# A change to a kernel

A Trainium2 kernel in raw Bass. Each change is traced through the code before it is run; then its result is given, and at the end why.

## The inputs

The reference program's inputs, by name, type and shape:

~~~text
x: float32 [16, 128, 128]
ctx_1024: float32 [16, 128, 128]
L0_xattn_igate_w: float32 [8, 384]
L0_xattn_igate_b: float32 [8]
L0_xattn_fgate_w: float32 [8, 384]
L0_xattn_fgate_b: float32 [8]
L0_xattn_ln_scale: float32 [128]
L0_ffn_k0: bool [256, 512]
L0_ffn_k1: bool [512, 512]
L0_ffn_k2: bool [512, 128]
L0_ffn_s0: float32 []
L0_ffn_s1: float32 []
L0_ffn_s2: float32 []
~~~

## The kernel

This version passes the check below. Parts that the changes do not touch are left out, as marked.

~~~python
from contextlib import ExitStack
import concourse.bass as bass
from concourse import mybir
F32 = mybir.dt.float32
F16 = mybir.dt.float16
BF16 = mybir.dt.bfloat16
U8 = mybir.dt.uint8
ALU = mybir.AluOpType
ACT = mybir.ActivationFunctionType
B, S, D = 16, 128, 128
NH = 8
DH = D // NH
GB = 4
NG = B // GB
FG = 2
NF = B // FG
FFN_LAG = 5
F = 512
FT = F // 128
FU = 2
ACT_HEADS = 2
FB = 3
LAST = 2 * FT // FU
VW = 32
ONE = DH
TOK = FG * S
XR = 3 * GB
LN_EPS = 1e-5
EPS = 1e-6
LOWEST = -3.0e38
DIRECT = GB
QT = 4
QH = NH // QT
NEVER = 1e30
QK_SCALE = 1.0 / DH ** 0.5
X2_SCALE = 2.0 ** 12
W0_SCALE = 2.0 ** -4
W1_SCALE = 2.0 ** -9
OUT_SCALE = 8.0 / (X2_SCALE * W0_SCALE * W1_SCALE)
def ffn_of_slot(n):
    f, r = divmod(n - FFN_LAG, FG)
    early, late = (([(f - 1, 3)], [(f, 0), (f, 1)]), ([(f - 1, LAST)], [(f, 2)]))[r]
    return tuple([(i, m) for i, m in part if 0 <= i < NF] for part in (early, late))
Y, Z = NF - 2, NF - 1
TAIL = [(Y - 2, LAST), (Y - 1, 2), (Y - 1, 3), (Y, 0), (Y, 1), (Y - 1, LAST), (Y, 2), (Y, 3), (Z, 0), (Z, 1), (Y, LAST), (Z, 2)]
SUMS = [at for n in range(B) for part in ffn_of_slot(n) for at in part] + TAIL
HIDDEN_SUMS = [at for at in SUMS if at[1] < LAST]
def opens_pair(n):
    return (n - FFN_LAG) % FG == 0 and 0 <= n - FFN_LAG < B
def sums_to(f, m):
    return SUMS.index((f, m)) + 1
def hidden_to(f, m):
    return HIDDEN_SUMS.index((f, m)) + 1
def xattn_ffn(nc, x, ctx_in, igate_w, igate_b, fgate_w, fgate_b, ln_scale, k0, k1, k2, s0, s1, s2, running_max, out):
    with ExitStack() as stack:
        def sb(name, shape, dt=F32):
            return stack.enter_context(nc.sbuf_tensor(name, shape, dt))
        def ps(name, shape, dt=F32):
            return stack.enter_context(nc.psum_tensor(name, shape, dt))
        def sem(name):
            return stack.enter_context(nc.semaphore(name))
        ident = sb("ident", [128, 128])
        ident16 = sb("ident16", [128, 128], F16)
        gate_rows = sb("gate_rows", [2 * NH, 3 * D])
        wq = sb("wq", [128, 2, VW])
        wkv = sb("wkv", [128, 2, VW])
        bias_in = sb("bias_in", [NH, 2])
        gate_b = sb("gate_b", [128, 3])
# ... lines 69 to 81 left out
        cs_in = sb("cs_in", [128, B, D])
        vals = sb("vals", [128, 2, GB, NH, VW])
        xn = sb("xn", [128, 2 * GB, D])
        st_q = sb("st_q", [128, GB, 6])
        mv_q = sb("mv_q", [128, GB, 2])
        ve_q = sb("ve_q", [128, GB])
        rs_q = sb("rs_q", [128, GB])
        qcT = sb("qcT", [128, 3, GB, 2, S])
        q_heads = sb("q_heads", [128, 2, GB, QH, S])
        f_drop = sb("f_drop", [128, S])
        f_abs = sb("f_abs", [128, S])
        f_exp = sb("f_exp", [128, S])
        f_ln = sb("f_ln", [128, S])
        cumf = sb("cumf", [128, S])
        a_row = sb("a_row", [128, S])
        max_row = sb("max_row", [128, 2, S])
        m_row = sb("m_row", [128, S])
        aT = sb("aT", [128, 3, GB, VW])
        em = sb("em", [128, 3, GB, VW])
        maxb = sb("maxb", [128, 2, GB, NH, S])
        dmat = sb("dmat", [128, 2, NH, S])
        cmat = sb("cmat", [128, 2, NH, S])
        oT = sb("oT", [128, 2, 2, S])
        den = sb("den", [128, 2, NH])
        hatt = sb("hatt", [128, 2, D])
        st_h = sb("st_h", [128, 2, 6])
        hsc = sb("hsc", [128, 2, D])
        x1 = sb("x1", [128, XR, D])
        st_x = sb("st_x", [128, 2, 6])
        mv_hx = sb("mv_hx", [128, 2, 2, 2])
        ve_hx = sb("ve_hx", [128, 2, 2])
# ... lines 113 to 121 left out
        pF = [ps(f"pF{i}", [128, 2, TOK], F32) for i in range(FB)]
        ctx_loaded = [sem(f"ctx_loaded{g}") for g in range(NG)]
        x_loaded = [sem(f"x_loaded{g}") for g in range(NG)]
        gatew_loaded = sem("gatew_loaded")
        ffnw_loaded = sem("ffnw_loaded")
# ... lines 127 to 141 left out
        vals_ready = sem("vals_ready")
        turned = sem("turned")
        turned_out = sem("turned_out")
        gates_ready = sem("gates_ready")
        f_ln_ready = sem("f_ln_ready")
        max_ready = sem("max_ready")
        a_ready = sem("a_ready")
        m_ready = sem("m_ready")
        am_turned = sem("am_turned")
        aT_ready = sem("aT_ready")
        am_taken = sem("am_taken")
        am_ready = sem("am_ready")
        max_stored = sem("max_stored")
        masked = sem("masked")
        max_spread = [[sem(f"max_spread{p}{j}") for j in range(GB)] for p in range(2)]
        heads_spread = [sem(f"heads_spread{p}") for p in range(2)]
        scores_ready = sem("scores_ready")
        exp_ready = sem("exp_ready")
        direct_spread = sem("direct_spread")
        direct_read = sem("direct_read")
        c_ready = sem("c_ready")
        pv_ready = sem("pv_ready")
        oT_ready = sem("oT_ready")
        o_turned = sem("o_turned")
        o_read = sem("o_read")
        h_stats = sem("h_stats")
        h_centre = sem("h_centre")
# ... lines 169 to 187 left out
        def group_rows(dram, g):
            return dram[GB * g:GB * (g + 1)].rearrange("b s d -> s b d")
        def ffn_place(f, m):
            if f == Z:
                return pS[:, m + 1].rearrange("p (a h) s -> p a (h s)", h=2)
            return pF[{0: 1, 1: 0, 2: 1, 3: 2, LAST: 2}[m]][:, :]
        def whole(bank):
            return bank[:, :].rearrange("p a (h s) -> p (a h) s", s=S)
        def direct_place(n, h):
            return whole(pF[h // 4])[:, h % 4]
        def turn_place(g, part):
            if g == 1:
                return pS[:, 1 - part]
            return whole(pF[{(0, 1): 1, (0, 0): 2}.get((g, part), 1 - part)])
        def gate_place(g):
            return whole(pF[2])[:, 0:2]
        def am_place(g):
            if g == 0:
                return pO[:, 2:4]
            return whole(pF[2])[:, 2:4]
        def last_place(u):
            return (pS[:, 0, 0:2].rearrange("p h s -> p (h s)"), pF[0][:, 0])[u]
        def last_sums_place(j):
            return (pS[:, 1, 0], pF[1][:, 0, 0:D])[j]
        def x2_turn(f):
            bank = pS[:, 0, 0:2].rearrange("p h s -> p (h s)") if f == Z else pF[0][:, 0]
            return bank.bitcast(F16).rearrange("p (e t) -> p e t", e=2)
        def hidden(f, m, part):
            tile = FU * m % FT
            return (h1 if m < LAST // 2 else h2)[:, f % 2, tile:tile + FU, part]
        def spread_head(queue, g, h):
            queue.dma_start(q_heads[DH * h:DH * (h + 1), g % 2, :, h % QH],
                            qcT[DH * h:DH * (h + 1), g % 3, :, 0]).then_inc(heads_spread[g % 2], 16)
        def store(sp, f):
            sp.wait_ge(out_ready, f + 1)
            sp.dma_start(out[FG * f:FG * (f + 1)].rearrange("b s d -> s b d"),
                         outb[:, f % 2]).then_inc(out_stored[f % 2], 16)
        block = stack.enter_context(nc.Block())
        @block.sync
        def _(sp):
            def load_x(g):
                sp.dma_start(xs[:, GB * g:GB * (g + 1)], group_rows(x, g)).then_inc(x_loaded[g], 16)
            def load_ctx(g):
                sp.dma_start(cs_in[:, GB * g:GB * (g + 1)], group_rows(ctx_in, g)).then_inc(ctx_loaded[g], 16)
            load_x(0)
            for n, bias in enumerate((igate_b, fgate_b)):
                sp.dma_start(bias_in[:, n:n + 1], bias.rearrange("(h a) -> h a", a=1)).then_inc(gatew_loaded, 16)
            load_x(1)
            load_ctx(1)
            for k_dram, k_in in ((k0, k0_in), (k1, k1_in), (k2, k2_in)):
                sp.dma_start(k_in[:, :, :], k_dram.rearrange("(c p) n -> p c n", p=128)).then_inc(ffnw_loaded, 16)
            load_x(2)
            def spread_heads(g):
                sp.wait_ge(q_heads_cleared[g % 2], 1)
                if g >= 2:
                    sp.wait_ge(scores_ready, 2 * GB * (g - 1))
                sp.wait_ge(turned_out, 2 * (g + 1))
                for h in range(ACT_HEADS if g == 0 else 0, NH):
                    spread_head(sp, g, h)
            spread_heads(0)
            load_x(3)
            load_ctx(2)
            load_ctx(3)
            spread_heads(1)
            for g in range(1, NG):
                p = g % 2
                sp.wait_ge(max_ready, g + 1)
                sp.dma_start(running_max[g], max_row[:, p, :]).then_inc(max_stored, 16)
                sp.wait_ge(max_stored, 16 * g)
                if g >= 3:
                    sp.wait_ge(exp_ready, GB * (g - 2))
                for j in range(GB):
                    sp.dma_start(maxb[:, p, j], running_max[g:g + 1, 32 * j:32 * j + NH].broadcast_to(
                        [128, NH, S])).then_inc(max_spread[p][j], 16)
                if g + 1 < NG:
                    spread_heads(g + 1)
            for f in range(Z):
                store(sp, f)
            for j in range(FG):
                sp.wait_ge(out_ready, NF + j)
                sp.dma_start(out[FG * Z + j], outb[:, Z % 2, j]).then_inc(out_stored[Z % 2], 16)
            for p in range(2):
                sp.wait_ge(out_stored[p], 16 * (NF // 2 + p * (FG - 1)))
        @block.tensor
        def _(pe):
            def turn(g, part):
                if part == 1:
                    pe.wait_ge(ctx_loaded[g], 16)
                else:
                    pe.wait_ge(xn_ready, GB * (g + 1))
                if g == 2:
                    pe.wait_ge(direct_read, 2 * DIRECT - part)
                if g == 3:
                    pe.wait_ge(turned_out, 2 * g - part)
                for n in range(GB * g, GB * (g + 1)):
                    last = pe.transpose(turn_place(g, part)[:, n % GB], cs_in[:, n] if part == 1 else xn[:, n % (2 * GB)], ident[:, :])
                last.then_inc(turned, 1)
            def gates(g):
                if g == 0:
                    pe.wait_ge(gatew_ready, 1)
                pe.wait_ge(turned_out, 2 * (g + 1))
                if g >= 2:
                    pe.wait_ge(am_taken, g)
                for n in range(2):
                    for part, w in enumerate((wq, wkv)):
                        for j in range(GB):
                            last = pe.matmul(gate_place(g)[32 * j:32 * j + VW, n], w[:, n, :], qcT[:, g % 3, j, part],
                                             start=(part == 0), stop=(part == 1))
                last.then_inc(gates_ready, 1)
            def turn_a(g):
                pe.wait_ge(a_ready, g + 1)
                if g >= 1:
                    pe.wait_ge(am_taken, g)
                pe.transpose(am_place(g)[:, 0], a_row[:, :], ident[:, :]).then_inc(am_turned, 1)
            def turn_m(g):
                pe.wait_ge(m_ready, g + 1)
                if g == 0:
                    pe.wait_ge(aT_ready, 1)
                pe.transpose(am_place(g)[:, 1], m_row[:, :], ident[:, :]).then_inc(am_turned, 1)
            def bar(n, half):
                if n >= 1:
                    pe.wait_ge(direct_read, 2 * (n - 1) + half + 1)
                pe.matmul(whole(pF[half]), ident_b[:, :], above[:, :].unsqueeze(1).broadcast_to([128, 4, S]),
                          start=True, stop=False)
            def spread_max(n, half):
                pe.wait_ge(max_ready, 1)
                rows = slice(32 * n, 32 * (n + 1))
                for h in range(4 * half, 4 * half + 4):
                    last = pe.matmul(direct_place(n, h), ident[rows, 32 * n + h:32 * n + h + 1].broadcast_to([32, 128]),
                                     max_row[rows, 0], start=False, stop=(h % 4 == 3))
                last.then_inc(direct_spread, 1)
            def bar_and_spread(n, half):
                bar(n, half)
                spread_max(n, half)
            def scores(n):
# ... lines 323 to 327 left out
                for q in range(QT):
                    if n >= 1 and q % 2 == 0:
                        pe.wait_ge(c_ready, 2 * (n - 1) + q // 2 + 1)
                    rows = slice(32 * q, 32 * (q + 1))
                    last = pe.matmul(pS[:, q, 0:QH].rearrange("p h s -> p (h s)"), qcT[rows, g % 3, j, 1],
# ... lines 333 to 335 left out
            def weigh(n):
# ... lines 337 to 341 left out
                for half in range(2):
                    pe.wait_ge(c_ready, 2 * n + half + 1)
                    for i in range(4):
                        h = 4 * half + i
# ... lines 346 to 348 left out
            def turn_o(n):
                pe.wait_ge(oT_ready, n + 1)
                for half in range(2):
                    last = pe.transpose(pO[:, 2 + half], oT[:, n % 2, half], ident[:, :])
                last.then_inc(o_turned, 1)
            def turn_x2(f):
# ... lines 355 to 357 left out
                elif f == Z:
                    pe.wait_ge(c_ready, 2 * B)
                else:
                    pe.wait_ge(ffn_low, hidden_to(f - 1, 1))
# ... lines 362 to 366 left out
            def ffn(f, m):
                if m == 0:
                    if f == 0:
                        pe.wait_ge(turned_out, 8)
                    elif f < Z:
                        pe.wait_ge(ffn_low, hidden_to(f - 1, 2))
                if m == 3:
                    if f == 0:
                        pe.wait_ge(am_taken, NG)
                    elif f < Z:
                        pe.wait_ge(out_ready, f)
                bank = ffn_place(f, m)
                if m == LAST:
                    for j in range(FG):
                        for k in range(FT):
                            if j == 0 and k == 0:
                                pe.wait_ge(ffn_low, hidden_to(f, LAST - 1))
                            for part in range(2):
                                last = pe.matmul(bank[:, 0, D * j:D * (j + 1)], h2[:, f % 2, k, part, S * j:S * (j + 1)],
                                                 w2[:, k], start=(k == 0 and part == 0),
                                                 stop=(k == FT - 1 and part == 1))
                    last.then_inc(ffn_sums, 1)
                    return
                for u in range(FU):
                    tile = (FU * m + u) % FT
                    columns = slice(128 * tile, 128 * (tile + 1))
                    if m < LAST // 2:
                        if m == 0:
                            pe.wait_ge(w02_ready, 2)
                            pe.wait_ge(x2T_ready, f + 1)
                        for part in range(2):
                            last = pe.matmul(bank[:, u], w0[:, columns], x2T[:, f % 2, part],
                                             start=(part == 0), stop=(part == 1))
                    else:
                        pe.wait_ge(w1_ready, 2)
                        for k in range(FT):
                            if u == 0 and k % FU == 0:
                                pe.wait_ge(ffn_low, hidden_to(f, k // FU))
                            for part in range(2):
                                last = pe.matmul(bank[:, u], w1[:, k, columns], h1[:, f % 2, k, part],
                                                 start=(k == 0 and part == 0), stop=(k == FT - 1 and part == 1))
                last.then_inc(ffn_sums, 1)
            def last_hidden():
                for u in range(FU):
                    tile = FU + u
                    if u == 0:
                        pe.wait_ge(x2T_ready, NF)
                    for k in range(FT):
                        for part in range(2):
                            last = pe.matmul(last_place(u), w1[:, k, 128 * tile:128 * (tile + 1)], h1[:, Z % 2, k, part],
                                             start=(k == 0 and part == 0), stop=(k == FT - 1 and part == 1))
                    last.then_inc(last_sums, 1)
            def last_out():
                for k in range(FT):
                    if k == 0:
                        pe.wait_ge(ffn_low, hidden_to(Z, FU))
                    if k >= FU:
                        pe.wait_ge(last_low_ready, k - FU + 1)
                    for j in range(FG):
                        for part in range(2):
                            last = pe.matmul(last_sums_place(j), h2[:, Z % 2, k, part, S * j:S * (j + 1)], w2[:, k],
                                             start=(k == 0 and part == 0), stop=(k == FT - 1 and part == 1))
                        if k == FT - 1:
                            last.then_inc(last_sums, 1)
            def keep_busy(products):
                for _ in range(products):
                    pe.matmul(pS[:, QT - 1, 0], ident[:, :], ident[:, :], start=True, stop=True)
# ... lines 434 to 440 left out
            for j in range(GB):
                last = pe.matmul(pF[0][32 * j:32 * j + VW, 0, 6 * NH:6 * NH + 2], ident[0:NH, 0:VW], bias_in[:, :], start=True, stop=True)
            last.then_inc(gatew_turned, 1)
            turn(0, 1)
# ... lines 445 to 461 left out
            for n in range(B):
# ... lines 463 to 465 left out
                if 0 < n < B:
                    scores(n)
                if n in (5, 7):
                    turn_a((n - 1) // 2)
                    turn_m((n - 1) // 2)
                if n == 3:
                    turn(2, 1)
                if 0 <= n - 1 < B:
                    weigh(n - 1)
                if n == 1:
                    turn_a(1)
                    turn_m(1)
                if n in (1, 2):
                    bar_and_spread(n + 1, 0)
                if n == 3:
                    turn(2, 0)
                if n == 6:
                    gates(3)
                if n == 4:
                    turn(3, 1)
                if opens_pair(n):
                    turn_x2((n - FFN_LAG) // FG)
                if n == 5:
                    turn(3, 0)
                for f, m in early:
                    ffn(f, m)
                if 0 <= n - 1 < B:
                    turn_o(n - 1)
                if n in (1, 2):
                    bar_and_spread(n + 1, 1)
                for f, m in late:
                    ffn(f, m)
            weigh(B - 1)
            ffn(Y - 2, LAST)
            turn_o(B - 1)
            ffn(Y - 1, 2)
            turn_x2(Y)
            ffn(Y - 1, 3)
            ffn(Y, 0)
            ffn(Y, 1)
            ffn(Y - 1, LAST)
# ... lines 507 to 516 left out
        def _(act):
            own = [0]
            def step(ins):
                own[0] += 1
                ins.then_inc(act_own, 1)
                act.wait_ge(act_own, own[0])
            def turn_out(g, part):
                act.wait_ge(turned, 2 * g + 2 - part)
                if g == 3:
                    act.wait_ge(scores_ready, 2 * GB)
                act.copy(qcT[:, g % 3, :, part], turn_place(g, part)).then_inc(turned_out, 1)
            def gate_logs(g):
                act.wait_ge(gates_ready, g + 1)
                if g >= 1:
                    act.wait_ge(a_ready, g)
                step(act.activation(f_abs[:, :], gate_place(g)[:, 1], ACT.Abs, bias=gate_b[:, 1:2]))
                act.activation(f_drop[:, :], gate_place(g)[:, 1], ACT.Relu, bias=gate_b[:, 2:3], scale=-1.0)
                step(act.activation(f_exp[:, :], f_abs[:, :], ACT.Exp, scale=-1.0))
                act.activation(f_ln[:, :], f_exp[:, :], ACT.Ln, bias=1.0).then_inc(f_ln_ready, 1)
            def ffn_weights_1(part):
                act.wait_ge(ffns_ready, 1)
                act.wait_ge(ffnw_loaded, 16 * 3)
                rows = slice(2 * part, 2 * part + 2)
                act.activation(w1[:, rows, :], k1_in[:, rows, :], ACT.Identity, bias=s_work[:, 6:7],
                               scale=s_work[:, 5:6]).then_inc(w1_ready, 1)
            def em_row(g):
                return em[:, g % 3].rearrange("p j h -> p (j h)")
            def take_a(g):
                act.wait_ge(am_turned, 1 if g == 0 else 2 * g + 2)
                act.copy(aT[:, g % 3].rearrange("p j h -> p (j h)"), am_place(g)[:, 0]).then_inc(aT_ready, 1)
            def take_m(g):
                act.wait_ge(am_turned, 2 * g + 2)
                if g >= 3:
                    act.wait_ge(o_read, GB * (g - 2))
                act.activation(em_row(g), am_place(g)[:, 1], ACT.Exp, scale=-1.0).then_inc(am_taken, 1)
            def em_guard(g):
                act.wait_ge(am_taken, g + 1)
                act.activation(em_row(g), em_row(g), ACT.Copy, bias=EPS).then_inc(am_ready, 1)
            def decay(n, heads):
                if n >= B:
                    return
                g, j = divmod(n, GB)
                if n < DIRECT:
                    act.wait_ge(direct_spread, 2 * n + heads[0] // 4 + 1)
                if heads[0] == 0:
                    act.wait_ge(aT_ready, g + 1)
                    if n >= DIRECT:
                        act.wait_ge(masked, n - DIRECT + 1)
                    if n >= 2:
                        act.wait_ge(c_ready, 2 * (n - 1))
                for h in heads:
                    source = direct_place(n, h) if n < DIRECT else maxb[:, g % 2, j, h]
                    last = act.activation(dmat[:, n % 2, h], source, ACT.Exp,
                                          bias=aT[:, g % 3, j, h:h + 1], scale=-1.0)
                if n < DIRECT:
                    last.then_inc(direct_read, 1)
                elif heads[-1] == NH - 1:
                    last.then_inc(exp_ready, 1)
            def take_o(n):
                act.wait_ge(pv_ready, n + 1)
                if n >= 2:
                    act.wait_ge(o_turned, n - 1)
                act.copy(oT[:, n % 2], pO[:, 0:2]).then_inc(oT_ready, 1)
            def take_x2T(f):
                act.wait_ge(x2_turned, f + 1)
                if f >= 2:
                    act.wait_ge(ffn_sums, sums_to(f - 2, LAST // 2 - 1))
                act.copy(x2T[:, f % 2], x2_turn(f)).then_inc(x2T_ready, 1)
            def x2_take_high(n):
                act.wait_ge(x2_ready, n + 1)
                if n >= 2 * FG:
                    act.wait_ge(x2_turned, n // FG - 1)
                act.copy(x2p[:, n % (2 * FG), 0], x2[:, n % 2]).then_inc(x2_high, 1)
            def high(f, m):
                if m == LAST:
                    return
                act.wait_ge(ffn_sums, sums_to(f, m))
                act.activation(hidden(f, m, 0), ffn_place(f, m), ACT.Relu).then_inc(ffn_high, 1)
            def last_high(u):
                act.wait_ge(last_sums, u + 1)
                act.activation(h2[:, Z % 2, FU + u, 0], last_place(u), ACT.Relu).then_inc(last_high_ready, 1)
# ... lines 598 to 600 left out
            act.dma_start(gate_rows[NH:2 * NH, :], fgate_w).then_inc(gatew_loaded, 16)
            act.dma_start(lns[:, :], ln_scale.rearrange("(a d) -> a d", a=1).broadcast_to([128, D])).then_inc(lns_loaded, 16)
            for i, s in enumerate((s0, s1, s2)):
                act.dma_start(s_in[:, i:i + 1], s.rearrange("(a d) -> a d", a=1).broadcast_to([128, 1])).then_inc(ffns_loaded, 16)
            act.wait_ge(consts_ready, 1)
            turn_out(0, 1)
            turn_out(0, 0)
            for h in range(ACT_HEADS):
                if h == 0:
                    act.wait_ge(q_heads_cleared[0], 1)
                    act.wait_ge(turned_out, 2)
                spread_head(act, 0, h)
            gate_logs(0)
            turn_out(1, 1)
            turn_out(1, 0)
            take_a(0)
            decay(0, range(NH // 2))
            decay(0, range(NH // 2, NH))
            take_m(0)
            em_guard(0)
            gate_logs(1)
            for n in range(B):
                for f, m in ffn_of_slot(n - 1)[1]:
                    high(f, m)
                if n in (4, 6):
                    gate_logs(n // 2)
                if n in (5, 7):
                    take_a((n - 1) // 2)
                    take_m((n - 1) // 2)
                    em_guard((n - 1) // 2)
                if n == 3:
                    turn_out(2, 1)
                if 0 <= n - 1 < B:
                    take_o(n - 1)
                if opens_pair(n):
                    take_x2T((n - FFN_LAG) // FG)
                if n == 3:
                    turn_out(2, 0)
                if n == 4:
                    turn_out(3, 1)
                if n == 5:
                    turn_out(3, 0)
                if n == 2:
                    take_a(1)
                    take_m(1)
                    em_guard(1)
                for half in range(2):
                    decay(n + 1, range(4 * half, 4 * half + 4))
                for f, m in ffn_of_slot(n)[0]:
                    high(f, m)
                if 0 <= n - 3 < B:
                    x2_take_high(n - 3)
                if n in (1, 2):
                    ffn_weights_1(n - 1)
            high(Y - 1, 0)
            take_o(B - 1)
            high(Y - 1, 1)
            x2_take_high(B - 3)
            high(Y - 1, 2)
            take_x2T(Y)
# ... lines 661 to 674 left out
        def _(dve):
            own = [0]
            def mark(ins):
                own[0] += 1
                ins.then_inc(dve_own, 1)
                return own[0]
            def step(ins):
                dve.wait_ge(dve_own, mark(ins))
            def q_statistics(n):
                if n >= B:
                    return None
                if n % GB == 0:
                    dve.wait_ge(x_loaded[n // GB], 16)
                return mark(dve.bn_stats(st_q[:, n % GB], xs[:, n]))
            def q_moments(n, stats):
                if n >= B:
                    return
                dve.wait_ge(dve_own, stats)
                if n >= GB:
                    dve.wait_ge(q_rstd, n - GB + 1)
                dve.bn_aggr(mv_q[:, n % GB], st_q[:, n % GB]).then_inc(q_stats, 1)
            def norm_q(n):
                if n >= B:
                    return
                dve.wait_ge(q_rstd, n + 1)
                dve.wait_ge(q_stats, n + 1)
                if n >= 2 * GB and n % GB == 0:
                    dve.wait_ge(turned, 2 * (n // GB - 1))
                dve.tensor_scalar(xn[:, n % (2 * GB)], xs[:, n], mv_q[:, n % GB, 0:1], rs_q[:, n % GB:n % GB + 1],
                                  ALU.subtract, ALU.mult).then_inc(xn_ready, 1)
            def gate_scans(g):
                dve.wait_ge(f_ln_ready, g + 1)
                step(dve.tensor_tensor_scan(cumf[:, :], f_drop[:, :], f_ln[:, :], 0.0, ALU.add, ALU.add))
                if g >= 1:
                    dve.wait_ge(am_turned, 2 * g)
                dve.scalar_tensor_tensor(out=a_row[:, :], in0=gate_place(g)[:, 0], scalar=gate_b[:, 0:1], in1=cumf[:, :],
                                         op0=ALU.add, op1=ALU.add).then_inc(a_ready, 1)
                dve.wait_ge(a_ready, g + 1)
                if g == 2:
                    dve.wait_ge(direct_spread, 2 * DIRECT)
                if g >= 3:
                    dve.wait_ge(max_stored, 16 * (g - 2))
                dve.tensor_tensor_scan(max_row[:, g % 2], a_row[:, :], a_row[:, :], LOWEST,
                                       ALU.max, ALU.max).then_inc(max_ready, 1)
                dve.wait_ge(max_ready, g + 1)
                dve.tensor_tensor(m_row[:, :], max_row[:, g % 2], cumf[:, :], ALU.subtract).then_inc(m_ready, 1)
            def make_c(n):
                if n < DIRECT:
                    dve.wait_ge(direct_read, 2 * n + 2)
                else:
                    dve.wait_ge(exp_ready, n - DIRECT + 1)
                if n >= 2:
                    dve.wait_ge(pv_ready, n - 1)
                for half in range(2):
                    part = slice(4 * half, 4 * half + 4)
                    dve.wait_ge(scores_ready, 2 * n + half + 1)
                    dve.scalar_tensor_tensor(out=cmat[:, n % 2, part].rearrange("p (q h) s -> p q (h s)", h=QH),
                                             in0=pS[:, QH * half:QH * half + QH, 0:QH].rearrange("p q h s -> p q (h s)"), scalar=QK_SCALE,
                                             in1=dmat[:, n % 2, part].rearrange("p (q h) s -> p q (h s)", h=QH),
                                             op0=ALU.mult, op1=ALU.mult).then_inc(c_ready, 1)
            def by_head(n):
                return pO[:, 2:4].rearrange("p a (i v) -> p (a i) v", v=VW)
            def normalizer_1(n):
                dve.wait_ge(o_turned, n + 1)
                dve.wait_ge(am_ready, n // GB + 1)
                return mark(dve.scalar_tensor_tensor(out=den[:, n % 2], in0=by_head(n)[:, :, ONE], scalar=EPS,
                                                     in1=em[:, n // GB % 3, n % GB, 0:NH],
                                                     op0=ALU.subtract, op1=ALU.max, reverse0=True))
            def normalizer_2(n, before):
                dve.wait_ge(dve_own, before)
                return mark(dve.scalar_tensor_tensor(out=den[:, n % 2], in0=by_head(n)[:, :, ONE], scalar=EPS,
                                                     in1=den[:, n % 2], op0=ALU.add, op1=ALU.max))
            def normalizer_3(n, before):
                dve.wait_ge(dve_own, before)
                return mark(dve.reciprocal(den[:, n % 2], den[:, n % 2]))
            def head_out(n, before):
                dve.wait_ge(dve_own, before)
                dve.tensor_tensor(hatt[:, n % 2].rearrange("p (h d) -> p h d", d=DH), by_head(n)[:, :, 0:DH],
                                  den[:, n % 2].unsqueeze(2).broadcast_to([128, NH, DH]), ALU.mult).then_inc(o_read, 1)
            def h_statistics(n):
                dve.wait_ge(o_read, n + 1)
                return mark(dve.bn_stats(st_h[:, n % 2], hatt[:, n % 2]))
            def h_moments(n, before):
                dve.wait_ge(dve_own, before)
                dve.bn_aggr(mv_hx[:, n % 2, 0], st_h[:, n % 2]).then_inc(h_stats, 1)
            def h_centred(n):
                if n == 0:
                    dve.wait_ge(lns_ready, 1)
                dve.wait_ge(h_stats, n + 1)
                dve.scalar_tensor_tensor(out=hsc[:, n % 2], in0=hatt[:, n % 2], scalar=mv_hx[:, n % 2, 0, 0:1],
                                         in1=lns[:, :], op0=ALU.subtract, op1=ALU.mult).then_inc(h_centre, 1)
            def residual(n):
                if not 0 <= n < B:
                    return
                if n >= XR and n % FG == 0:
                    dve.wait_ge(out_ready, (n - XR) // FG + 1)
                dve.wait_ge(h_centre, n + 1)
                dve.wait_ge(hx_rstd, n + 1)
                dve.scalar_tensor_tensor(out=x1[:, n % XR], in0=hsc[:, n % 2], scalar=rs_hx[:, n % 2, 0:1],
                                         in1=xs[:, n], op0=ALU.mult, op1=ALU.add).then_inc(x1_ready, 1)
            def x_statistics(n):
                dve.wait_ge(x1_ready, n + 1)
                return mark(dve.bn_stats(st_x[:, n % 2], x1[:, n % XR]))
            def x_moments(n, before):
                dve.wait_ge(dve_own, before)
                dve.bn_aggr(mv_hx[:, (n + 1) % 2, 1], st_x[:, n % 2]).then_inc(x_stats, 1)
            def norm_x(n):
                if not 0 <= n < B:
                    return
                e = n % 2
                dve.wait_ge(hx_rstd, n + 2)
                dve.wait_ge(x_stats, n + 1)
                if n >= 2:
                    dve.wait_ge(x2_low, n - 1)
                dve.tensor_scalar(x2[:, e], x1[:, n % XR], mv_hx[:, 1 - e, 1, 0:1], rs_hx[:, 1 - e, 1:2],
                                  ALU.subtract, ALU.mult).then_inc(x2_ready, 1)
            def low(f, m):
                if m == LAST:
# ... lines 793 to 795 left out
                    dve.scalar_tensor_tensor(out=outb[:, f % 2].rearrange("p j d -> p (j d)"), in0=ffn_place(f, m)[:, 0],
                                             scalar=s_work[:, 7:8],
                                             in1=x1[:, FG * f % XR:FG * f % XR + FG].rearrange("p j d -> p (j d)"),
                                             op0=ALU.mult, op1=ALU.add).then_inc(out_ready, 1)
                    return
                dve.wait_ge(ffn_high, hidden_to(f, m))
                dve.scalar_tensor_tensor(out=hidden(f, m, 1), in0=ffn_place(f, m), scalar=0.0, in1=hidden(f, m, 0),
                                         op0=ALU.max, op1=ALU.subtract).then_inc(ffn_low, 1)
            def last_low(u):
                dve.wait_ge(last_high_ready, u + 1)
                dve.scalar_tensor_tensor(out=h2[:, Z % 2, FU + u, 1], in0=last_place(u), scalar=0.0, in1=h2[:, Z % 2, FU + u, 0],
                                         op0=ALU.max, op1=ALU.subtract).then_inc(last_low_ready, 1)
            def last_out(j):
                dve.wait_ge(last_sums, FU + j + 1)
                if j == 0:
                    dve.wait_ge(out_stored[Z % 2], 16 * (Z // 2))
                dve.scalar_tensor_tensor(out=outb[:, Z % 2, j], in0=last_sums_place(j), scalar=s_work[:, 7:8],
                                         in1=x1[:, (FG * Z + j) % XR], op0=ALU.mult, op1=ALU.add).then_inc(out_ready, 1)
            def ffn_weights_0_2():
                dve.wait_ge(ffnw_loaded, 16 * 3)
                step(dve.tensor_tensor(w0[:, :], k0_in[:, 0], k0_in[:, 1], ALU.subtract))
                dve.wait_ge(ffns_ready, 1)
                dve.tensor_scalar(w0[:, :], w0[:, :], s_work[:, 4:5], None, ALU.mult).then_inc(w02_ready, 1)
                dve.tensor_scalar(w2[:, :, :], k2_in[:, :, :], 2.0, 1.0, ALU.mult, ALU.subtract).then_inc(w02_ready, 1)
            def gate_cols(part):
                return pF[0][0:D, 0, 2 * NH * part:2 * NH * (part + 1)].rearrange("p (n h) -> p n h", n=2)
# ... lines 822 to 825 left out
            def q_group(g):
                at = q_statistics(GB * g)
                for n in range(GB * g, GB * (g + 1)):
                    after = q_statistics(n + 1) if n + 1 < GB * (g + 1) else None
                    q_moments(n, at)
                    at = after
            def norm_group(g):
                for n in range(GB * g, GB * (g + 1)):
                    norm_q(n)
# ... lines 835 to 840 left out
            step(dve.tensor_copy(wkv[:, :, 0:NH], gate_cols(1)))
            dve.tensor_tensor(wkv[:, :, 0:NH], gate_cols(2), wkv[:, :, 0:NH], ALU.add).then_inc(gatew_ready, 1)
            q_group(1)
            norm_group(1)
# ... lines 845 to 921 left out
        def _(pool):
            own = [0]
            def step(ins):
                own[0] += 1
                ins.then_inc(pool_own, 1)
                pool.wait_ge(pool_own, own[0])
            def rstd(dst, var, work, scale):
                step(pool.tensor_scalar(work, var, LN_EPS, scale, ALU.add, ALU.mult))
                return pool.tensor_tensor(dst, work, minus_half[:, :].broadcast_to(list(dst.shape)), ALU.pow)
            def q_scale(n, count=1):
                if n >= B:
                    return
                e = n % GB
                pool.wait_ge(q_stats, n + count)
                if n >= GB:
                    pool.wait_ge(xn_ready, n + count - GB)
                step(pool.tensor_scalar(ve_q[:, e:e + count], mv_q[:, e:e + count, 1], LN_EPS, None, ALU.add))
                pool.tensor_tensor(rs_q[:, e:e + count], ve_q[:, e:e + count],
                                   minus_half[:, :].broadcast_to([128, count]), ALU.pow).then_inc(q_rstd, count)
            def take_values(n):
                if n >= B:
                    return
                g, j = divmod(n, GB)
                if j == 0:
                    pool.wait_ge(ctx_loaded[g], 16)
                if n >= 2 * GB:
                    pool.wait_ge(pv_ready, n - 2 * GB + 1)
                pool.tensor_copy(vals[:, g % 2, j, :, 0:DH], cs_in[:, n].rearrange("p (h d) -> p h d", d=DH)).then_inc(vals_ready, 1)
            def mask(n):
                if not DIRECT <= n < B:
                    return
                g, j = divmod(n, GB)
                pool.wait_ge(max_spread[g % 2][j], 16 * ((g + 1) // 2))
                for h in range(0, NH, QH):
                    part = maxb[:, g % 2, j, h:h + QH]
                    last = pool.affine_select(out=part, in_=part, compare_op=ALU.is_ge, fill=NEVER,
                                              base=0, pattern=[[0, QH], [1, S]], channel_multiplier=-1)
                last.then_inc(masked, 1)
            def hx_scale(n):
                e = n % 2
                parts = slice(0 if n < B else 1, 1 if n == 0 else 2)
                if n < B:
                    pool.wait_ge(h_stats, n + 1)
                if n >= 1:
                    pool.wait_ge(x_stats, n)
                if 2 <= n < B + 2:
                    pool.wait_ge(x1_ready, n - 1)
                if n >= 3:
                    pool.wait_ge(x2_ready, n - 2)
                rstd(rs_hx[:, e, parts], mv_hx[:, e, parts, 1], ve_hx[:, e, parts], X2_SCALE ** -2).then_inc(hx_rstd, 1)
            def x2_take_low(n):
                pool.wait_ge(x2_high, n + 1)
                pool.tensor_tensor(x2p[:, n % (2 * FG), 1], x2[:, n % 2], x2p[:, n % (2 * FG), 0], ALU.subtract).then_inc(x2_low, 1)
            def ffn_scalars():
                pool.wait_ge(ffns_loaded, 16 * 3)
                step(pool.tensor_scalar(s_work[:, 0:2], s_in[:, 0:2], 0.0, 2.0, ALU.is_ge, ALU.mult))
                step(pool.tensor_scalar(s_work[:, 0:2], s_work[:, 0:2], 1.0, None, ALU.subtract))
                step(pool.tensor_tensor(s_work[:, 2:4], s_work[:, 0:2], s_in[:, 0:2], ALU.mult))
                step(pool.tensor_scalar(s_work[:, 4:5], s_work[:, 0:1], W0_SCALE, None, ALU.mult))
                step(pool.tensor_scalar(s_work[:, 5:6], s_work[:, 1:2], 2.0 * W1_SCALE, None, ALU.mult))
                step(pool.tensor_scalar(s_work[:, 6:7], s_work[:, 1:2], -W1_SCALE, None, ALU.mult))
                step(pool.tensor_tensor(s_work[:, 7:8], s_work[:, 2:3], s_work[:, 3:4], ALU.mult))
                step(pool.tensor_tensor(s_work[:, 7:8], s_work[:, 7:8], s_in[:, 2:3], ALU.mult))
                pool.tensor_scalar(s_work[:, 7:8], s_work[:, 7:8], OUT_SCALE, None, ALU.mult).then_inc(ffns_ready, 1)
            step(pool.memset(minus_half[:, :], -0.5))
            step(pool.memset(ident[:, :], 0.0))
            pool.affine_select(out=ident[:, :], in_=ident[:, :], compare_op=ALU.not_equal, fill=1.0, base=0,
                               pattern=[[-1, 128]], channel_multiplier=1).then_inc(ident_ready, 1)
            pool.wait_ge(ident_ready, 1)
            step(pool.tensor_copy(ident16[:, :], ident[:, :]))
            step(pool.tensor_copy(ident_b[:, :], ident[:, :]))
            step(pool.memset(above[:, :], NEVER))
            step(pool.affine_select(out=above[:, :], in_=above[:, :], compare_op=ALU.is_gt, fill=0.0,
                                    base=0, pattern=[[-1, S]], channel_multiplier=1))
            step(pool.memset(vals[:, :, :, :, DH:VW], 0.0))
            pool.memset(vals[:, :, :, :, ONE:ONE + 1], 1.0).then_inc(consts_ready, 1)
            pool.wait_ge(consts_ready, 1)
            pool.memset(q_heads[:, 1], 0.0).then_inc(q_heads_cleared[1], 1)
            q_scale(0, GB)
            q_scale(GB, GB)
            ffn_scalars()
            take_values(0)
            take_values(1)
            q_scale(2 * GB, GB)
            pool.wait_ge(lns_loaded, 16)
            pool.tensor_scalar(lns[:, :], lns[:, :], 1.0 / X2_SCALE, None, ALU.mult).then_inc(lns_ready, 1)
            for n in range(B + 3):
                mask(n + 2)
                if n < 2:
                    take_values(n + 2)
                take_values(n + GB)
                if 0 <= n - 3 < B:
                    x2_take_low(n - 3)
                q_scale(n + 3 * GB)
                if 0 <= n - 1 < B + 1:
                    hx_scale(n - 1)
_INS = ['x', 'ctx_1024', 'L0_xattn_igate_w', 'L0_xattn_igate_b', 'L0_xattn_fgate_w', 'L0_xattn_fgate_b',
        'L0_xattn_ln_scale', 'L0_ffn_k0', 'L0_ffn_k1', 'L0_ffn_k2', 'L0_ffn_s0', 'L0_ffn_s1', 'L0_ffn_s2']
def kernel(**inputs):
    import numpy as np
# ... lines 1022 to 1025 left out
    for name in _INS:
        a = np.ascontiguousarray(inputs[name])
        arrays[f"in_{name}"] = a
        args.append(nc.dram_tensor(f"in_{name}", a.shape, mybir.dt.from_np(a.dtype), kind="ExternalInput").ap())
    running_max = nc.dram_tensor("running_max", [NG, 128, S], F32, kind="Internal").ap()
    out = nc.dram_tensor("out", [B, S, D], F32, kind="ExternalOutput").ap()
    xattn_ffn(nc, *args, running_max, out)
    result = run_bass_kernel_spmd(nc, [arrays], core_ids=[0])
    return result.results[0]["out"]
~~~

## The check

Each version is built for the chip and then run in the instruction-level simulator with its race detector on. The run must end, and the outputs must be finite and agree with the reference within bounds. A version can fail by a data race, a semaphore race, a deadlock, NaN or inf, wrong values, a read of memory that it has not written, or a refusal by the build. The simulator fills memory that was never written with NaN and refuses most reads of bytes that still belong to an earlier tile.

## Change 1, to the kernel above

~~~diff
--- before.py
+++ after.py
@@ -28,7 +28,7 @@
 LN_EPS = 1e-5
 EPS = 1e-6
 LOWEST = -3.0e38
-DIRECT = GB
+DIRECT = 2
 QT = 4
 QH = NH // QT
 NEVER = 1e30
@@ -97,6 +97,7 @@
         max_row = sb("max_row", [128, 2, S])
         m_row = sb("m_row", [128, S])
         aT = sb("aT", [128, 3, GB, VW])
+        neg_a0 = sb("neg_a0", [128, GB - DIRECT, VW])
         em = sb("em", [128, 3, GB, VW])
         maxb = sb("maxb", [128, 2, GB, NH, S])
         dmat = sb("dmat", [128, 2, NH, S])
@@ -152,8 +153,9 @@
         am_taken = sem("am_taken")
         am_ready = sem("am_ready")
         max_stored = sem("max_stored")
-        masked = sem("masked")
-        max_spread = [[sem(f"max_spread{p}{j}") for j in range(GB)] for p in range(2)]
+        negative_a0 = sem("negative_a0")
+        negatives_placed = sem("negatives_placed")
+        max_added = [[sem(f"max_added{p}{j}") for j in range(GB)] for p in range(2)]
         heads_spread = [sem(f"heads_spread{p}") for p in range(2)]
         scores_ready = sem("scores_ready")
         exp_ready = sem("exp_ready")
@@ -245,6 +247,8 @@
                 for h in range(ACT_HEADS if g == 0 else 0, NH):
                     spread_head(sp, g, h)
             spread_heads(0)
+            sp.wait_ge(max_ready, 1)
+            sp.dma_start(running_max[0], max_row[:, 0, :]).then_inc(max_stored, 16)
             load_x(3)
             load_ctx(2)
             load_ctx(3)
@@ -253,12 +257,6 @@
                 p = g % 2
                 sp.wait_ge(max_ready, g + 1)
                 sp.dma_start(running_max[g], max_row[:, p, :]).then_inc(max_stored, 16)
-                sp.wait_ge(max_stored, 16 * g)
-                if g >= 3:
-                    sp.wait_ge(exp_ready, GB * (g - 2))
-                for j in range(GB):
-                    sp.dma_start(maxb[:, p, j], running_max[g:g + 1, 32 * j:32 * j + NH].broadcast_to(
-                        [128, NH, S])).then_inc(max_spread[p][j], 16)
                 if g + 1 < NG:
                     spread_heads(g + 1)
             for f in range(Z):
@@ -475,7 +473,7 @@
                 if n == 1:
                     turn_a(1)
                     turn_m(1)
-                if n in (1, 2):
+                if n + 1 in range(2, DIRECT):
                     bar_and_spread(n + 1, 0)
                 if n == 3:
                     turn(2, 0)
@@ -491,7 +489,7 @@
                     ffn(f, m)
                 if 0 <= n - 1 < B:
                     turn_o(n - 1)
-                if n in (1, 2):
+                if n + 1 in range(2, DIRECT):
                     bar_and_spread(n + 1, 1)
                 for f, m in late:
                     ffn(f, m)
@@ -543,7 +541,11 @@
                 return em[:, g % 3].rearrange("p j h -> p (j h)")
             def take_a(g):
                 act.wait_ge(am_turned, 1 if g == 0 else 2 * g + 2)
-                act.copy(aT[:, g % 3].rearrange("p j h -> p (j h)"), am_place(g)[:, 0]).then_inc(aT_ready, 1)
+                row = aT[:, g % 3].rearrange("p j h -> p (j h)")
+                if g == 0:
+                    act.copy(row, am_place(g)[:, 0]).then_inc(aT_ready, 1)
+                else:
+                    act.activation(row, am_place(g)[:, 0], ACT.Copy, scale=-1.0).then_inc(aT_ready, 1)
             def take_m(g):
                 act.wait_ge(am_turned, 2 * g + 2)
                 if g >= 3:
@@ -552,26 +554,26 @@
             def em_guard(g):
                 act.wait_ge(am_taken, g + 1)
                 act.activation(em_row(g), em_row(g), ACT.Copy, bias=EPS).then_inc(am_ready, 1)
-            def decay(n, heads):
-                if n >= B:
-                    return
-                g, j = divmod(n, GB)
-                if n < DIRECT:
-                    act.wait_ge(direct_spread, 2 * n + heads[0] // 4 + 1)
-                if heads[0] == 0:
-                    act.wait_ge(aT_ready, g + 1)
-                    if n >= DIRECT:
-                        act.wait_ge(masked, n - DIRECT + 1)
+            def decay_direct(n, half):
+                act.wait_ge(direct_spread, 2 * n + half + 1)
+                if half == 0:
+                    act.wait_ge(aT_ready, 1)
                     if n >= 2:
                         act.wait_ge(c_ready, 2 * (n - 1))
-                for h in heads:
-                    source = direct_place(n, h) if n < DIRECT else maxb[:, g % 2, j, h]
-                    last = act.activation(dmat[:, n % 2, h], source, ACT.Exp,
-                                          bias=aT[:, g % 3, j, h:h + 1], scale=-1.0)
+                for h in range(4 * half, 4 * half + 4):
+                    last = act.activation(dmat[:, n % 2, h], direct_place(n, h), ACT.Exp, bias=aT[:, 0, n, h:h + 1], scale=-1.0)
+                last.then_inc(direct_read, 1)
+            def decay(n):
+                if n >= B:
+                    return
                 if n < DIRECT:
-                    last.then_inc(direct_read, 1)
-                elif heads[-1] == NH - 1:
-                    last.then_inc(exp_ready, 1)
+                    for half in range(2):
+                        decay_direct(n, half)
+                    return
+                g, j = divmod(n, GB)
+                act.wait_ge(max_added[g % 2][j], 16 * (1 + (n - 2 * GB >= DIRECT)))
+                act.wait_ge(c_ready, 2 * (n - 1))
+                act.activation(dmat[:, n % 2], maxb[:, g % 2, j], ACT.Exp, scale=-1.0).then_inc(exp_ready, 1)
             def take_o(n):
                 act.wait_ge(pv_ready, n + 1)
                 if n >= 2:
@@ -614,8 +616,7 @@
             turn_out(1, 1)
             turn_out(1, 0)
             take_a(0)
-            decay(0, range(NH // 2))
-            decay(0, range(NH // 2, NH))
+            decay(0)
             take_m(0)
             em_guard(0)
             gate_logs(1)
@@ -640,12 +641,11 @@
                     turn_out(3, 1)
                 if n == 5:
                     turn_out(3, 0)
-                if n == 2:
+                if n == 1:
                     take_a(1)
                     take_m(1)
                     em_guard(1)
-                for half in range(2):
-                    decay(n + 1, range(4 * half, 4 * half + 4))
+                decay(n + 1)
                 for f, m in ffn_of_slot(n)[0]:
                     high(f, m)
                 if 0 <= n - 3 < B:
@@ -712,8 +712,8 @@
                 dve.wait_ge(a_ready, g + 1)
                 if g == 2:
                     dve.wait_ge(direct_spread, 2 * DIRECT)
-                if g >= 3:
-                    dve.wait_ge(max_stored, 16 * (g - 2))
+                if g >= 2:
+                    dve.wait_ge(max_stored, 16 * (g - 1))
                 dve.tensor_tensor_scan(max_row[:, g % 2], a_row[:, :], a_row[:, :], LOWEST,
                                        ALU.max, ALU.max).then_inc(max_ready, 1)
                 dve.wait_ge(max_ready, g + 1)
@@ -947,16 +947,32 @@
                 if n >= 2 * GB:
                     pool.wait_ge(pv_ready, n - 2 * GB + 1)
                 pool.tensor_copy(vals[:, g % 2, j, :, 0:DH], cs_in[:, n].rearrange("p (h d) -> p h d", d=DH)).then_inc(vals_ready, 1)
-            def mask(n):
+            def place_negatives(n):
                 if not DIRECT <= n < B:
                     return
                 g, j = divmod(n, GB)
-                pool.wait_ge(max_spread[g % 2][j], 16 * ((g + 1) // 2))
+                if n == DIRECT:
+                    pool.wait_ge(aT_ready, 1)
+                    pool.tensor_scalar(neg_a0[:, :, 0:NH], aT[:, 0, DIRECT:GB, 0:NH], -1.0, None, ALU.mult).then_inc(negative_a0, 1)
+                    pool.wait_ge(negative_a0, 1)
+                if n >= GB:
+                    pool.wait_ge(aT_ready, g + 1)
+                if n - 2 * GB >= DIRECT:
+                    pool.wait_ge(exp_ready, n - 2 * GB - DIRECT + 1)
+                source = neg_a0[:, j - DIRECT] if g == 0 else aT[:, g % 3, j]
                 for h in range(0, NH, QH):
-                    part = maxb[:, g % 2, j, h:h + QH]
-                    last = pool.affine_select(out=part, in_=part, compare_op=ALU.is_ge, fill=NEVER,
-                                              base=0, pattern=[[0, QH], [1, S]], channel_multiplier=-1)
-                last.then_inc(masked, 1)
+                    last = pool.affine_select(out=maxb[:, g % 2, j, h:h + QH],
+                                              in_=source[:, h:h + QH].unsqueeze(2).broadcast_to([128, QH, S]),
+                                              compare_op=ALU.is_ge, fill=NEVER, base=0, pattern=[[0, QH], [1, S]], channel_multiplier=-1)
+                last.then_inc(negatives_placed, 1)
+            def add_max(n):
+                if not DIRECT <= n < B:
+                    return
+                g, j = divmod(n, GB)
+                pool.wait_ge(max_stored, 16 * (g + 1))
+                pool.wait_ge(negatives_placed, n - DIRECT + 1)
+                pool.dma_start(maxb[:, g % 2, j], running_max[g:g + 1, 32 * j:32 * j + NH].broadcast_to([128, NH, S]),
+                               accum_op=ALU.add).then_inc(max_added[g % 2][j], 16)
             def hx_scale(n):
                 e = n % 2
                 parts = slice(0 if n < B else 1, 1 if n == 0 else 2)
@@ -1002,11 +1018,16 @@
             ffn_scalars()
             take_values(0)
             take_values(1)
+            for n in range(DIRECT, GB):
+                place_negatives(n)
+                add_max(n)
             q_scale(2 * GB, GB)
             pool.wait_ge(lns_loaded, 16)
             pool.tensor_scalar(lns[:, :], lns[:, :], 1.0 / X2_SCALE, None, ALU.mult).then_inc(lns_ready, 1)
             for n in range(B + 3):
-                mask(n + 2)
+                if n + 3 >= GB:
+                    place_negatives(n + 3)
+                    add_max(n + 3)
                 if n < 2:
                     take_values(n + 2)
                 take_values(n + GB)
~~~

### Trace

**Step 1. The hunks in order.**
- `DIRECT` goes from 4 to 2. Users include PE `turn(2,·)`, ACT `decay`, `make_c`, `gate_scans(2)`, and the new Pool code.
- `neg_a0` `[128, 2, 32]` F32 is new, 256 bytes per partition.
- Semaphores `masked` and `max_spread` go. `negative_a0`, `negatives_placed` and `max_added[p][j]` come.
- SP: `running_max[0]` is now stored after `spread_heads(0)`.
- SP: the `max_stored` wait, the `exp_ready` wait and the `maxb` loads leave the group loop.
- PE: the direct spreads for tokens 2 and 3 go.
- ACT: `take_a` negates for g >= 1. `decay` splits into `decay_direct` and one whole activation. Group 1's take moves from slot 2 to slot 1.
- DVE: `gate_scans` waits `max_stored` 16*(g-1) from g = 2.
- Pool: `mask` becomes `place_negatives` plus the accumulating DMA `add_max`. Tokens 2 and 3 come before the loop, token n+3 inside it.

**Step 2. Direct tokens and PSUM.** Is any place reused too early with DIRECT = 2? `n + 1 in range(2, DIRECT)` is empty. The spreads for tokens 0 and 1 lie in omitted lines. Four increments of `direct_read` come from ACT, ordered n0h0, n0h1, n1h0, n1h1. `turn(2,1)` writes `pF[0]` after 3, past n1h0. `turn(2,0)` writes `pF[1]` after 4, past n1h1. Both places are free on these counts.

**Step 3. Sign and mask.** The old exponent was a - max. For g = 0, `aT` stays positive and `neg_a0` holds its negative for j = 2, 3. For g >= 1, `aT` is already negative. The select keeps -a where `s - p >= 0` and places 1e30 elsewhere. The DMA adds max, and `scale=-1.0` gives exp(a - max), or 0 where masked. Token 2 uses `neg_a0[:, 0]` and token 3 uses `neg_a0[:, 1]`. Columns 0:8 are written before `pool.wait_ge(negative_a0, 1)` passes. The values agree.

**Step 4. Operand legality.** `pool.dma_start(..., accum_op=ALU.add)` is issued from GpSimd. The Trainium skill's page "DMA: Bandwidth & Descriptors" permits accumulation there only. Both sides are F32, and every destination element is named once. The selects read and write SBUF. The large activation is `[128, 8, 128]` on both sides. No rule is broken.

**Step 5. `maxb` reuse.** Token 10 shares [0][2] with token 2: `exp_ready` >= 10-8-2+1 = 1 is token 2's read. Token 12 waits for 3, which is token 4's read. Token 15 waits for 6, token 7's. Tokens 8 and 9 use places that group 0 never filled. Decay counts: token 2 waits 16, token 8 waits 16, token 10 waits 32, token 15 waits 32. Second increments of one `max_added` follow `exp_ready` of the first use, so those counts are unambiguous. `dmat` slots are guarded by `c_ready` 2(n-1).

**Step 6. Slot 1 take on ACT.** Does `take_a(1)` before `decay(2)` close a cycle? It needs `am_turned` 4. PE issues `turn_a(1)` and `turn_m(1)` in slot 1 after `weigh(0)`, before `scores(2)` and `turn_o(0)`. `turn_a(1)` needs `am_taken` 1, given before ACT's loop. `a_ready` 2 cannot stand behind `make_c(2)`, since PE must pass `turn_a(1)` before `scores(2)`. ACT's `take_o(0)` needs only `weigh(0)`. No printed cycle appears.

**Step 7. Pool order.** `place_negatives(2)` needs `aT_ready` 1, and `add_max(2)` needs the first store, hence `max_ready` 1. Both now stand before `q_scale(2 * GB, GB)`. They hang only if DVE runs `norm_group(2)` before `gate_scans(0)`; those DVE lines are left out. In Pool's loop, n = 1 needs `aT_ready` 2, from ACT slot 1. n = 5 needs `aT_ready` 3, from ACT slot 5, whose PE source precedes `turn_o(4)` and therefore `hx_scale(4)`. n = 9 needs `aT_ready` 4, from slot 7. The printed order holds.

**Step 8. `aT` slot 0.** `take_a(3)` overwrites it at ACT slot 7. Pool's read finished before `add_max(2)`, which `decay(2)` awaited much earlier on ACT. Closed by `max_added`.

**Step 9. Who meets `max_stored`?** Four SP DMAs add 16 each to one semaphore. The removed `sp.wait_ge(max_stored, 16 * g)` kept successive stores apart. Now `add_max(2)` runs `pool.wait_ge(max_stored, 16)` for store 0. May store 1 be in flight by then? SP issues it after `turned_out` 4, `q_heads_cleared[1]` (given before Pool reaches `add_max`) and `max_ready` 2. `gate_scans(1)` waits `f_ln_ready` 2 and `am_turned` 2; behind these stand `gate_logs(1)`, `decay(0)` and `take_m(0)`. None printed waits on store 0's completion. The same DMA page says that two DMAs in flight on one semaphore can fill each other's count, and that one issuing queue gives no completion order. So 16 can be a mix of both stores while part of `running_max[0]` is unwritten. Only an omitted DVE order, `norm_group(2)` before `gate_scans(1)`, would bind store 1 behind Pool's wait, through `q_rstd`.

**Step 10. The other groups.** Store 2 needs `gate_logs(2)` in ACT slot 4, after `decay(4)`, which needs `add_max(4)` and its wait for 32. That count is safe. `gate_scans(2)` waiting 16 is safe too, since 32 was already reached. Store 3 against the wait for 48 in `add_max(8)`: store 3 needs `scores_ready` 16 and `max_ready` 4. `gate_logs(3)` in ACT slot 6 follows `decay(6)`, not `decay(8)`. No printed line orders store 3 after that Pool wait, so this is a second place of the same kind, again subject to the omitted DVE order.

**Step 11. `max_row` reuse.** Group 2's scan overwrites slot 0 after `direct_spread` 4 and store 0. Group 3's overwrites slot 1 after 32. By step 10 both counts are settled by then.

**Step 12. Weighing.** Arithmetic, masking, operands and `maxb` reuse come out sound. A hang needs an unlikely hidden DVE order. The strongest finding is the shared `max_stored`, first at `add_max(2)` with stores 0 and 1 both able to raise it, then at `add_max(8)`. The forecast is a semaphore race, held with moderate confidence because the omitted DVE sequence could supply the missing order.

Verdict before the run: it fails with a semaphore race (chance of passing: 42 in 100).

### Result

The version failed with a semaphore race.

~~~text
SemaphoreRace: SP (I-85) increments semaphore 138:max_stored from 16 to 32 and is not ordered after Pool (I-2461)'s wait for it >= 16, which can be met by SP (I-70) (incremented it to 16) and also by this update: on hardware the wait may pass after either.
~~~

## Trying a fix

Step 9 found it: SP (I-70) and SP (I-85), the stores of groups 0 and 1, both raise max_stored around Pool (I-2461)'s wait for 16. A repair must put each store after its predecessor's completion; one SP wait does so, covering step 10's place too.

~~~diff
--- before.py
+++ after.py
@@ -257,4 +257,5 @@
                 p = g % 2
                 sp.wait_ge(max_ready, g + 1)
+                sp.wait_ge(max_stored, 16 * g)
                 sp.dma_start(running_max[g], max_row[:, p, :]).then_inc(max_stored, 16)
                 if g + 1 < NG:
~~~

Store g is issued only after the 16 * g increments of stores 0 to g - 1, so every later increment is ordered after those that the Pool and DVE waits count. SP waits only for its own earlier DMAs, which adds no cycle and no memory. The remaining risk is a second fault that this race hid, for instance in the accumulating DMA or in the left-out order of DVE. Passing is likely. Chance of passing: 84 in 100.

The patched version passed the check.

The pass confirms that holding each store until its predecessors complete removes the reported race; the version was not run on a chip. The wait cures the fault and gives up overlap between successive stores, as the deleted SP wait did. "A repair must put each store after its predecessor's completion" is too strong: a semaphore per store would cure it too.

## Why change 1 failed

For a wait for at least a count, an uncounted increment is safe if it is ordered after the wait, or after the increments that the wait counted. The Trainium skill's page "DMA: Bandwidth & Descriptors" gives the ground: DMAs in flight on one semaphore can fill each other's count. Before the change SP itself read the stores back, and its wait after each store kept the next one behind it. A chip could add a partly stored `running_max[0]` into `maxb`; that harm was not run.

The trace in hindsight. The forecast was right, and step 9 decided it; `add_max(3)` makes the same wait as `add_max(2)`. Steps 7, 9 and 10 leaned on the omitted DVE order. The result settles that this order did not bind store 1 behind Pool's wait, and the pass of the patched version, whose Pool and DVE lines are unchanged, settles for the simulator that step 7's hang does not occur. The word "only" in steps 7 and 9 is too strong. SP now issues `load_x(3)` after its wait for `max_ready` 1, so `q_group(3)` before `gate_scans(0)` would hang too. `q_group(3)` before `gate_scans(1)` would also bind store 1 behind Pool's wait, because `q_moments(12)` waits for `q_rstd` 9. Step 10's second place, store 3 against the wait for 48 in `add_max(8)`, was not reported. The patched version cannot have it, because store 3 is issued only after 48 is reached.

To carry over. When a change moves the consumer of a DMA's completion to another engine and drops the issuer's own wait between successive DMAs, check that the next DMA on that semaphore is ordered after the consumer's wait or after the completions that the wait counts.
